# A change to a kernel

A Trainium2 kernel in raw Bass. Each change is traced through the code before it is run; then its result is given, and at the end why.

## The inputs

From the reference program:

~~~python
kernel_name = 'mk_macaron_d4_jaxref_r8_d9d932'
~~~

The reference program's inputs, by name, type and shape:

~~~text
L0_attn_x: float32 [4, 512, 128]
L0_attn_qkv_w: float32 [384, 128]
L0_attn_qkv_b: float32 [384]
L0_attn_proj_w: float32 [128, 128]
L0_attn_proj_b: float32 [128]
L0_attn_rel_pos_emb: float32 [255, 128]
L0_ffn_gate_w: float32 [8, 128]
L0_ffn_w1: float32 [8, 128, 512]
L0_ffn_b1: float32 [8, 512]
L0_ffn_w2: float32 [8, 512, 128]
L0_ffn_b2: float32 [8, 128]
L1_attn_Wq1: float32 [64, 128]
L1_attn_Wk1: float32 [64, 128]
L1_attn_Wq2: float32 [128, 128]
L1_attn_Wk2: float32 [128, 128]
L1_attn_Wv: float32 [128, 128]
L1_attn_Wo: float32 [128, 128]
L1_attn_bo: float32 [128]
L1_ffn_gate_weight: float32 [8, 128]
L1_ffn_w_gate: float32 [8, 64, 128]
L1_ffn_w_up: float32 [8, 64, 128]
L1_ffn_w_down: float32 [8, 128, 64]
L1_ffn_ws_gate: float32 [128, 128]
L1_ffn_ws_up: float32 [128, 128]
L1_ffn_ws_down: float32 [128, 128]
L2_attn_W_in: float32 [128, 256]
L2_attn_b_in: float32 [256]
L2_attn_W_out: float32 [128, 128]
L2_attn_b_out: float32 [128]
L2_ffn_w_gate: float32 [8, 128]
L2_ffn_w_in: float32 [8, 512, 128]
L2_ffn_w_out: float32 [8, 128, 512]
L3_attn_ln_gamma: float32 [128]
L3_attn_ln_beta: float32 [128]
L3_attn_W_qkv: float32 [384, 128]
L3_attn_b_qkv: float32 [384]
L3_attn_W_out: float32 [128, 128]
L3_attn_b_out: float32 [128]
L3_ffn_wg: float32 [128, 8]
L3_ffn_w1: float32 [8, 128, 512]
L3_ffn_b1: float32 [8, 512]
L3_ffn_w2: float32 [8, 512, 128]
L3_ffn_b2: float32 [8, 128]
~~~

## The kernel

This version passes the check below. Parts that the changes do not touch are left out, as marked.

~~~python
from contextlib import ExitStack
import concourse.bass as bass
from concourse import mybir
from concourse.bass import IndirectOffsetOnAxis
F32 = mybir.dt.float32
BF16 = mybir.dt.bfloat16
F16 = mybir.dt.float16
U32 = mybir.dt.uint32
ALU = mybir.AluOpType
ACT = mybir.ActivationFunctionType
AX = mybir.AxisListType.X
P = 128
B, T, D = 4, 512, 128
TOKENS = B * T
TILES = TOKENS // P
GROUP = T // P
E = 8
HID = 512
CH = HID // P
HEADS, HD = 16, 8
# ... lines 21 to 26 left out
def semaphores(g, name):
    def sem(n):
        g.spent.append((name, g.nc.alloc_semaphore(f"{name}_{n}")))
        return g.spent[-1][1]
    return sem
def clear_semaphores(g, kept=()):
# ... lines 33 to 38 stand in the diff
        self.rstd, self.xn = sem("ln_rstd"), sem("ln_rows")
        self.xnt_psum, self.xnt = sem("ln_rows_transposed"), sem("ln_columns")
        self.twice = twice
        self.gate = gate
        if gate is not None:
            self.logits_psum, self.logits = sem("ln_logits_psum"), sem("ln_logits")
        if twice:
            self.inner_var, self.affine = sem("ln_inner_var"), sem("ln_affine")
# ... lines 47 to 67 left out
def ln_rows(g, v, s, b, src=None):
    src = g.x if src is None else src
    v.wait_ge(s.rstd, b + 1)
    for i in range(GROUP * b, GROUP * (b + 1)):
        g.nc.vector.tensor_scalar(g.xn[:, i, 0:D], src[:, i, 0:D], g.moments[:, i, 0:1],
                                  g.rstd[:, i:i + 1], ALU.subtract, ALU.mult).then_inc(s.xn, 1)
class TwofoldNorm:
    def __init__(self, g, sb, s):
        self.g, self.s = g, s
        self.var, self.rstd = sb("ln_var_pair", [P, 2, TILES]), sb("ln_rstd_pair", [P, 2, TILES])
        self.factor, self.shift = sb("ln_factor", [P, TILES]), sb("ln_shift", [P, TILES])
# ... lines 79 to 88 left out
    def roots(self, pool, b):
# ... lines 90 to 92 left out
        g.nc.gpsimd.tensor_tensor(self.rstd[:, :, cols], self.var[:, :, cols],
                                  g.neg_half[:, None, cols].to_broadcast([P, 2, GROUP]), ALU.pow).then_inc(s.rstd, 1)
    def rows(self, v, b):
        g, nc, s, cols = self.g, self.g.nc, self.s, slice(GROUP * b, GROUP * (b + 1))
        v.wait_ge(s.rstd, b + 1)
        for i in range(GROUP * b, GROUP * (b + 1)):
            nc.vector.tensor_scalar(g.xn[:, i, 0:D], g.x[:, i, :], g.moments[:, i, 0:1], self.rstd[:, 1, i:i + 1],
                                    ALU.subtract, ALU.mult).then_inc(s.xn, 1)
# ... lines 101 to 103 left out
    def residual(self, act, b):
        g, s = self.g, self.s
        act.wait_ge(s.xn, GROUP * (b + 1))
# ... lines 107 to 110 left out
def ln_transpose(g, pe, s, b, bank, one_bank=False):
    pe.wait_ge(s.xn, GROUP * (b + 1))
    if one_bank and b >= 1:
        pe.wait_ge(s.xnt if s.gate is None else s.logits, b)
# ... lines 115 to 151 left out
def write_untaken(g, queue, mixtures):
    for n in mixtures:
        rows = g.dispatched[n]
        queue.dma_start(rows.rearrange("(p j) d -> p j d", p=P),
                        g.untaken[:, None, :].to_broadcast([P, rows.shape[0] // P, D + 1])).then_inc(g.untaken_written[n], 16)
def zero_returned(g, queue, half):
    rows = g.returned[half * TOKENS:(half + 1) * TOKENS, :]
    queue.dma_start(rows.rearrange("(p j) d -> p j d", p=P),
                    g.untaken[:, None, 0:D].to_broadcast([P, TILES, D])).then_inc(g.returned_zeroed, 16)
class Lead:
    def __init__(self, g, beside, routing):
        sem = semaphores(g, "setup")
        self.g, self.beside, self.routing = g, beside, routing
        self.loaded = [sem(f"x_loaded{b}") for b in range(B)]
        self.small_loaded, self.made, self.ident_made = sem("small_loaded"), sem("made"), sem("ident_made")
        self.masked, self.numbered = sem("masks"), sem("rows_numbered")
        self.ln = LayerNormSems(sem, gate=g.gates[:, 0, :])
        self.rank_bank = g.bank[4:8]
        self.steps = 0
    def sync(self, sp):
        g = self.g
        for b in range(B):
            sp.dma_start(g.x[:, GROUP * b:GROUP * (b + 1), :],
                         g.a["x"][b * T:(b + 1) * T, :].rearrange("(i p) d -> p i d", p=P)).then_inc(self.loaded[b], 16)
# ... lines 176 to 201 left out
    def scalar(self, act):
        g = self.g
        act.wait_ge(self.masked, 6)
        g.nc.scalar.copy(g.xn[:, :, D], g.token[:, 0:TILES]).then_inc(self.numbered, 1)
# ... lines 206 to 208 left out
    def vector(self, v):
        g, nc, ln, routing = self.g, self.g.nc, self.ln, self.routing
# ... lines 211 to 217 left out
        for b in range(B):
            v.wait_ge(self.loaded[b], 16)
# ... lines 220 to 224 left out
        for b in range(B + 1):
            if b < B:
                v.wait_ge(ln.logits, b + 1)
                routing.choose(v, 0, b)
            if b >= 1:
                routing.place(v, 0, GROUP * (b - 1), GROUP, self.rank_bank[b - 1])
        self.beside.sum_heads(v)
    def after(self, pool, ins):
# ... lines 233 to 239 stand in the diff
        pool.wait_ge(self.ident_made, 1)
        nc.gpsimd.affine_select(out=g.ident[:], in_=g.ident[:], compare_op=ALU.not_equal, fill=1.0,
                                base=0, pattern=[[-1, P]], channel_multiplier=1).then_inc(self.ident_made, 1)
        pool.wait_ge(self.ident_made, 2)
        after(nc.gpsimd.tensor_copy(g.identb[:], g.ident[:]))
        after(nc.gpsimd.tensor_copy(beside.identh[:], g.ident[:]))
        after(nc.gpsimd.memset(g.onesb[:], 1.0))
        after(nc.gpsimd.affine_select(out=g.beforeb[:], in_=g.onesb[:], compare_op=ALU.is_ge, fill=0.0,
                                      base=-1, pattern=[[1, P]], channel_multiplier=-1))
        after(nc.gpsimd.iota(g.token_i[:], pattern=[[P, 2 * TILES]], base=0, channel_multiplier=1))
        after(nc.gpsimd.tensor_copy(g.token[:], g.token_i[:]))
        for b in range(B):
# ... lines 252 to 258 stand in the diff
        for part in range(PARTS):
            after(nc.gpsimd.affine_select(out=chunks, in_=chunks, compare_op=ALU.not_equal, fill=1.0,
                                          base=-part * E, pattern=[[-2, E // 2], [-1, 2], [0, P // 2]], channel_multiplier=1))
        after(nc.gpsimd.memset(g.mask_kq[:], 0.0))
        after(nc.gpsimd.affine_select(out=g.mask_kq[:], in_=g.mask_kq[:], compare_op=ALU.is_ge, fill=MASKED,
                                      base=0, pattern=[[1, P]], channel_multiplier=-1))
        after(nc.gpsimd.memset(g.mask_qk[:], 0.0))
        after(nc.gpsimd.affine_select(out=g.mask_qk[:], in_=g.mask_qk[:], compare_op=ALU.is_ge, fill=MASKED,
                                      base=0, pattern=[[-1, P]], channel_multiplier=1))
        pool.wait_ge(self.routing.scattered, 16 * TILES)
        for part, unit in enumerate((RelativeBias.UNIT, 1.0)):
            for half in range(2):
                rows = slice(HALF * half, HALF * half + HALF)
                after(nc.gpsimd.affine_select(out=beside.flips[rows, part], in_=beside.flips[rows, part], compare_op=ALU.not_equal,
                                              fill=unit, base=1 - P, pattern=[[HALF, 2], [1, P]], channel_multiplier=1))
# ... lines 274 to 276 left out
def first_max_step(g, step, scores, best, work, onehot, tie):
    v, tiles = g.nc.vector, scores.shape[1]
    wide = [P, tiles, E]
# ... lines 280 to 288 left out
class Routing:
    CHOOSE, PLACE = 5, 7
    def __init__(self, g, ctx, name, n, choices, cap):
        sem = semaphores(g, name)
        sb = lambda n, shape, dt=F32: ctx.enter_context(g.nc.sbuf_tensor(f"{name}_{n}", shape, dt))
        self.g, self.choices, self.cap = g, choices, cap
        self.slots, self.dispatched, self.untaken_written = E * cap, g.dispatched[n], g.untaken_written[n]
        self.step, self.chosen, self.counted, self.taken, self.slots_ready, self.scattered = (sem(n) for n in (
            "routing_step", "chosen", "ranks_counted", "ranks_taken", "slots", "scattered"))
        self.steps = 0
        picks = choices * TILES
        self.best, self.tie = sb("best", [P, choices, TILES]), sb("expert_from_last", [P, choices, TILES])
# ... lines 301 to 306 stand in the diff
        self.steps += 1
        ins.then_inc(self.step, 1)
    def own_last(self, v):
        if self.steps:
            v.wait_ge(self.step, self.steps)
    def choose_step(self, v, step, c, b):
# ... lines 313 to 315 left out
        if step == 0 and c == 1:
            v.wait_ge(self.chosen, self.choices * b + 1)
# ... lines 318 to 329 left out
    def count(self, pe, b, bank):
        g, nc = self.g, self.g.nc
        pe.wait_ge(self.chosen, self.choices * b + 1)
# ... lines 333 to 356 left out
    def place_step(self, v, step, c, first, tiles, bank):
# ... lines 358 to 364 left out
        elif step == 1:
            v.wait_ge(self.chosen, self.choices * ((first + tiles) // GROUP - 1) + c + 1)
# ... lines 367 to 378 left out
        else:
            ops.tensor_scalar(self.scatter_i[:, mine], self.slot[:, mine], OUT_OF_BOUNDS, None, ALU.add
                              ).then_inc(self.slots_ready, 1)
# ... lines 382 to 400 stand in the diff
    sizes = [P] * full + [rest] * (rest > 0)
    nt = len(sizes)
    picks = choices * TILES
    tile_loads = 1 + (rest > 0)
    with ExitStack() as ctx:
        sem = semaphores(g, name)
        sb = lambda n, shape, dt=F32: ctx.enter_context(nc.sbuf_tensor(f"{name}_{n}", shape, dt))
        ln = None if last else LayerNormSems(sem, twice, gate)
        small_loaded = sem("biases_loaded")
        w_loaded = [sem("w_loaded0"), sem("w_loaded1")]
        d_loaded = [sem("slots_loaded0"), sem("slots_loaded1")]
        route, exp_in, exp_out = sem("route"), sem("exp_in"), sem("exp_out")
        dt_psum, dt_ready = sem("slots_transposed"), sem("slot_columns")
# ... lines 414 to 421 stand in the diff
        b2_sb = sb("b2", [P, E, D])
        w1_sb = [sb(f"w1_{i}", [P, HID]) for i in range(2)]
        w2_sb = [sb(f"w2_{i}", [P, CH, D]) for i in range(2)]
        d_sb = [sb(f"slots_{i}", [P, nt, D + 1]) for i in range(2)]
        dt_sb = [sb(f"slot_columns_{i}", [P, cap]) for i in range(2)]
        h_sb = [sb(f"hidden_{i}", [P, CH, cap]) for i in range(2)]
        o_sb = [sb(f"out_{i}", [P, nt, D]) for i in range(2)]
        slot_token = [sb(f"slot_tokens_{i}", [P, nt], U32) for i in range(2)]
# ... lines 430 to 441 left out
        o_bank = g.bank[6:8]
        last_bank = [g.bank[7], g.bank[6], g.bank[0], g.bank[1]]
        block = ctx.enter_context(nc.Block(no_gpsimd_drain=True))
        @block.sync
        def _(sp):
# ... lines 447 to 465 left out
            sp.wait_ge(routing.scattered, 16 * picks)
            for i in range(2):
                load_slots(i, i)
            if lead:
                zero_returned(g, sp, 0)
                prefetch.load(sp)
            for e in range(E - 2):
# ... lines 473 to 476 left out
                load_weights(e + 2, e % 2)
                if beside and e < beside.STEPS:
# ... lines 479 to 484 stand in the diff
                for c in range(choices):
                    at = c * TILES + GROUP * b
                    sp.dma_start(back[:, at:at + GROUP, :],
                                 g.returned[c * TOKENS + b * T:c * TOKENS + (b + 1) * T, :].rearrange("(j p) d -> p j d", p=P)
                                 ).then_inc(returned[b], 16)
            if follow:
                follow.first_operands(sp)
            if last:
                for b in range(B):
                    sp.wait_ge(added, choices * GROUP * (b + 1))
# ... lines 495 to 498 left out
        def _(pe):
# ... lines 500 to 505 left out
            pe.wait_ge(routing.taken, B + choices - 1)
# ... lines 507 to 525 left out
            def last_output(e, i):
                pe.wait_ge(h_ready, CH * (e + 1))
                for t, n in enumerate(sizes):
                    if t == 1:
                        pe.wait_ge(o_ready, e + 2)
                    for c in range(CH):
                        mm = nc.tensor.matmul(last_bank[t][0:n, 0:D],
# ... lines 533 to 538 stand in the diff
                    hidden(2 * k + i, i, k + 1)
                    turn_slots(2 * k + i + 1, 1 - i, k + 1 + i)
                    pe.wait_ge(o_ready, 2 * k + i + 1)
                    output(2 * k + i, i)
            for e in (E - 2, E - 1):
                hidden(e, e % 2, E // 2)
                if e == E - 2:
# ... lines 546 to 560 stand in the diff
        def _(act):
            if lead:
                lead.scalar(act)
            if choices == 2:
                nc.scalar.copy(xn2[:, :, 0:D], g.xn[:, :, 0:D])
                nc.scalar.copy(xn2[:, :, D], g.token[:, TILES:2 * TILES]).then_inc(numbered, 1)
            act.wait_ge(exp_in, 1)
            nc.scalar.activation(expd[:] if choices == 1 else expd[:, :, 0], expd[:] if choices == 1 else expd[:, :, 0],
# ... lines 569 to 573 left out
            def hidden(e, i):
                for c in range(CH):
                    act.wait_ge(h_psum, CH * e + c + 1)
                    nc.scalar.activation(h_sb[i][:, c, :], h_bank[c][:, 0:cap], ACT.Relu,
                                         bias=b1_sb[:, bass.ds(e * CH + c, 1)]).then_inc(h_ready, 1)
# ... lines 579 to 599 left out
        def _(v):
# ... lines 601 to 607 left out
            nc.vector.memset(g.spare[:], 0.0).then_inc(o_ready, 2)
# ... lines 609 to 630 left out
            for e in range(E):
# ... lines 632 to 634 left out
                if e >= 2:
                    v.wait_ge(stored[i], 16 * nt * (nth - 1))
# ... lines 637 to 640 left out
                if e == E - 1:
                    for t, m in enumerate(sizes):
                        v.wait_ge(o_psum, e + t + 1)
                        nc.vector.tensor_tensor(o_sb[i][0:m, t, :], last_bank[t][0:m, 0:D], b2_sb[0:m, e, :],
                                                ALU.add).then_inc(o_ready, 1)
# ... lines 646 to 650 left out
                nc.vector.tensor_tensor(o_sb[i][:, 0:full, :], o_bank[i][:, 0:full * D].rearrange("p (t d) -> p t d", d=D),
                                        b2_sb[:, e:e + 1, :].to_broadcast([P, full, D]), ALU.add).then_inc(o_ready, 1)
            def add_rows(b):
                v.wait_ge(returned[b], 16 * choices)
                for c in range(choices):
                    if c:
                        v.wait_ge(added, (choices * b + c) * GROUP)
# ... lines 658 to 661 left out
            for b in range(B + 1):
                if b < B:
                    add_rows(b)
                    if not last:
                        v.wait_ge(added, choices * GROUP * (b + 1))
# ... lines 667 to 670 left out
                if not last and 0 <= b - 1 < B:
                    if twice:
                        twofold.rows(v, b - 1)
                    else:
                        ln_rows(g, v, ln, b - 1)
# ... lines 676 to 687 stand in the diff
                    pool.wait_ge(o_ready, e + 3 + (t if e == E - 1 else 0))
                    nc.gpsimd.indirect_dma_start(
                        out=g.returned[0:choices * TOKENS, :],
                        out_offset=IndirectOffsetOnAxis(ap=slot_token[e % 2][0:m, t:t + 1], axis=0),
                        in_=o_sb[e % 2][0:m, t, :], in_offset=None,
                        bounds_check=choices * TOKENS - 1, oob_is_err=False).then_inc(stored[e % 2], 16)
                if follow and e < E - 1:
# ... lines 695 to 697 left out
            if not last:
                for b in range(B):
                    if twice:
                        twofold.roots(pool, b)
                    else:
                        ln_rstd(g, pool, ln, b)
                    if follow and b == 1:
# ... lines 705 to 726 stand in the diff
        denom = sb("denom", [P, TILES])
        combine = sb("combine", [P, TILES, E])
        combine_parts = sb("combine_parts", [P, TILES, P], BF16)
# ... lines 730 to 732 left out
        hid = sb("hid", [P, 2, chunks, T])
        xnt_bank, turn_bank = g.bank[0], g.bank[1]
        g_bank, u_bank = g.bank[2:4], g.bank[4:6]
        cb_bank, y_bank = g.bank[6], g.bank[7]
        units = [(b, c) for b in range(B) for c in range(chunks)]
# ... lines 738 to 746 stand in the diff
                write_untaken(g, sp, fill)
# ... lines 748 to 754 stand in the diff
                    pe.wait_ge(summed, b)
                for i in range(GROUP):
                    for c in range(chunks):
                        mm = nc.tensor.matmul(y_bank[:, i * D:(i + 1) * D], hid[:, b % 2, c, i * P:(i + 1) * P],
                                              wd_sb[:, c, :], start=(c == 0), stop=(c == chunks - 1))
                mm.then_inc(y_psum, 1)
            def gate_up(k):
                b, c = units[k]
                columns = xnt[:, b * T:(b + 1) * T]
                if k >= 2:
                    pe.wait_ge(silu_done, k - 1)
                    pe.wait_ge(gated, k - 1)
# ... lines 767 to 801 left out
        def _(act):
# ... lines 803 to 807 left out
            for k, (b, c) in enumerate(units):
                act.wait_ge(g_psum, k + 1)
                if k >= 2:
                    act.wait_ge(gated, k - 1)
# ... lines 812 to 824 left out
        def _(v):
# ... lines 826 to 847 left out
            def add(b):
                v.wait_ge(y_psum, b + 1)
                rows = g.x[:, GROUP * b:GROUP * (b + 1), :].rearrange("p t d -> p (t d)")
                nc.vector.scalar_tensor_tensor(rows, y_bank[:], 0.5, rows, ALU.mult, ALU.add).then_inc(summed, 1)
# ... lines 852 to 881 left out
        def _(pool):
            for b in range(B):
                ln_rstd(g, pool, ln, b)
class ExpertProducts:
    STEPS = 4
    def __init__(self, g, ctx, name, products):
        sem = semaphores(g, name)
        self.g, self.products = g, products
        self.loaded = [sem(f"loaded{i}") for i in range(2)]
        self.product, self.copied = sem("product"), sem("copied")
        self.w_in = ctx.enter_context(g.nc.sbuf_tensor(f"{name}_in", [P, 2, 4 * CH, D], F32))
        self.w_out = ctx.enter_context(g.nc.sbuf_tensor(f"{name}_out", [P, 2, 4 * CH, D], F32))
    def load(self, sp, e):
        a, i, pair = self.g.a, e // 2, slice(2 * CH * (e % 2), 2 * CH * (e % 2 + 1))
        rows = slice(2 * e * HID, 2 * (e + 1) * HID)
        for dst, src in ((self.w_in, a["l2_w_in"]), (self.w_out, a["l2_w_out"])):
            sp.dma_start(dst[:, i, pair, :], src[rows, :].rearrange("(c p) d -> p c d", p=P)).then_inc(self.loaded[i], 16)
    def multiply(self, pe, banks):
        for i in range(2):
            pe.wait_ge(self.loaded[i], 64)
            for e in range(4):
                for c in range(CH):
                    mm = self.g.nc.tensor.matmul(banks[i][:, e * D:(e + 1) * D], self.w_in[:, i, e * CH + c, :],
                                                 self.w_out[:, i, e * CH + c, :], start=(c == 0), stop=(c == CH - 1))
            mm.then_inc(self.product, 1)
    def copy(self, act, banks):
        for i in range(2):
            act.wait_ge(self.product, i + 1)
            self.g.nc.scalar.copy(self.products[:, i, :], banks[i][:]).then_inc(self.copied, 1)
def ffn2(g, name, products, gate=None, prefetch=None):
    nc, a = g.nc, g.a
    with ExitStack() as ctx:
        sem = semaphores(g, name)
        sb = lambda n, shape, dt=F32: ctx.enter_context(nc.sbuf_tensor(f"{name}_{n}", shape, dt))
# ... lines 916 to 945 left out
        def _(sp):
# ... lines 947 to 949 left out
        def _(pe):
            for k, (b, u) in enumerate(units):
# ... lines 952 to 956 left out
                at = k % len(order)
# ... lines 958 to 965 left out
        def _(act):
# ... lines 967 to 987 left out
        def _(v):
# ... lines 989 to 1006 left out
            sums, last = 0, {}
# ... lines 1008 to 1021 left out
            def add_shares(b):
                v.wait_ge(summed, b + 1)
                v.wait_ge(partial, (b + 1) * (sum(len(turn) for turn in by_dve) * GROUP))
                tiles = slice(GROUP * b, GROUP * b + len(by_act))
# ... lines 1026 to 1039 left out
        def _(pool):
# ... lines 1041 to 1047 left out
class RecurrenceWeights:
    def __init__(self, g, ctx):
        sb = lambda n, shape: ctx.enter_context(g.nc.sbuf_tensor(f"rec2_{n}", shape, F32))
        self.g, self.loaded = g, semaphores(g, "rec2")("weights_loaded")
        self.win, self.wout = sb("win", [P, 2 * D]), sb("wout", [P, D])
        self.bin, self.bout = sb("bin", [P, 2]), sb("bout", [P, D])
    def load(self, sp):
        a = self.g.a
        for dst, src in ((self.win, a["l2_win"]), (self.wout, a["l2_wout"]), (self.bin, a["l2_bin"]),
                         (self.bout, a["l2_bout"].partition_broadcast(P))):
            sp.dma_start(dst[:], src).then_inc(self.loaded, 16)
def recurrence2(g, name, weights, gate):
    nc, a = g.nc, g.a
    with ExitStack() as ctx:
        sem = semaphores(g, name)
        sb = lambda n, shape, dt=F32: ctx.enter_context(nc.sbuf_tensor(f"{name}_{n}", shape, dt))
        ln = LayerNormSems(sem, gate=gate)
        proj, sig, step = sem("projected"), sem("sigmoids"), sem("step")
        loaded, win, wout, bin_sb, bout = weights.loaded, weights.win, weights.wout, weights.bin, weights.bout
# ... lines 1067 to 1075 left out
        def _(pe):
# ... lines 1077 to 1105 left out
        def _(act):
# ... lines 1107 to 1122 left out
        def _(v):
# ... lines 1124 to 1128 left out
            def add(b):
                v.wait_ge(y_psum, b + 1)
                rows = g.x[:, GROUP * b:GROUP * (b + 1), :]
# ... lines 1132 to 1157 left out
        def _(pool):
            for b in range(B):
                ln_rstd(g, pool, ln, b)
GROUPS = 4
GH = HEADS // GROUPS
NG = B * GROUPS
RING = 4
# ... lines 1165 to 1168 left out
HALF = 64
# ... lines 1170 to 1178 left out
class RelativeBias:
    L = 3 * P
# ... lines 1181 to 1184 left out
    def __init__(self, g, ctx, name, kq, qk, flips):
        sem = semaphores(g, name)
        sb = lambda n, shape, dt=F32: ctx.enter_context(g.nc.sbuf_tensor(f"{name}_{n}", shape, dt))
        self.g, self.kq, self.qk, self.flips = g, kq, qk, flips
        self.loaded, self.summed, self.less_last, self.split, self.lines_filled = (sem(n) for n in (
            "loaded", "summed", "less_last", "split", "lines_filled"))
        self.turned, self.lined, self.stored, self.tiled = (sem(n) for n in (
            "turned", "lined", "lines_stored", "tiled"))
        self.tables = sb("tables", [P, 3, P])
        self.sums = sb("sums", [P, 3, HEADS])
        self.rest = sb("rest", [P, HEADS])
        self.parts = sb("parts", [P, 3, HEADS], F16)
        self.line = sb("line", [self.ROWS, self.L], F16)
        self.identh = sb("identh", [P, P], F16)
    def load(self, sp):
        a = self.g.a
        for k, src in enumerate((a["l0_rel"], a["l0_rel_back"], a["l0_rel"][P - 1, :].partition_broadcast(P))):
            sp.dma_start(self.tables[:, k, :], src).then_inc(self.loaded, 16)
# ... lines 1203 to 1236 left out
    def load_tiles(self, sp, step):
        half, chunk = divmod(step, 2)
        rows = slice(HALF * half, HALF * half + HALF)
        at = half * self.L + HALF * chunk
# ... lines 1241 to 1249 left out
class AttentionWeights:
    def __init__(self, g, ctx, kind):
        sb = lambda n, shape: ctx.enter_context(g.nc.sbuf_tensor(f"att{kind}_{n}", shape, F32))
        self.g, self.layer, self.projected_apart = g, f"l{kind}", kind != 1
        self.loaded = semaphores(g, f"att{kind}")("weights_loaded")
        self.wo, self.bo = sb("wo", [P, D]), sb("bo", [P, D])
        if self.projected_apart:
            self.wq, self.wk, self.wv = sb("wq", [P, P]), sb("wk", [P, P]), sb("wv", [P, P])
            self.bq, self.bk, self.bv = sb("bq", [P, 1]), sb("bk", [P, 1]), sb("bv", [P, D])
            self.loads = 16 * 8
        else:
            self.wqk = sb("wqk", [P, T])
            self.loads = 16 * 3
    def load(self, sp):
        part = lambda n: self.g.a[f"{self.layer}_{n}"]
        if self.projected_apart:
            pairs = [(self.wq, part("wq")), (self.wk, part("wk")), (self.wv, part("wv")), (self.bq, part("bq")),
                     (self.bk, part("bk")), (self.bv, part("bv").partition_broadcast(P))]
        else:
            pairs = [(self.wqk, part("wqk"))]
        for dst, src in pairs + [(self.wo, part("wo")), (self.bo, part("bo").partition_broadcast(P))]:
            sp.dma_start(dst[:], src).then_inc(self.loaded, 16)
class AttentionStart:
    def __init__(self, g, ctx, name, weights):
        sem = semaphores(g, name)
        sb = lambda n, shape, dt=F32: ctx.enter_context(g.nc.sbuf_tensor(f"{name}_{n}", shape, dt))
        self.g, self.weights, self.scale = g, weights, HD ** -0.5
        self.ones_placed, self.values_zeroed, self.q_scaled = sem("ones_placed"), sem("values_zeroed"), sem("query_bias_scaled")
        self.proj, self.taken, self.hi_ready, self.rem_ready, self.mid_ready, self.parts_ready = (sem(n) for n in (
            "projected", "projections_taken", "high_parts", "remainders", "middle_parts", "parts"))
        self.written, self.first_written = sem("terms_written"), sem("first_terms_written")
        self.op_loaded = [sem(f"operands{i}") for i in range(RING)]
        self.bq_scaled = sb("bq_scaled", [P, 1])
        self.rest, self.parts = sb("qk", [P, 2, T]), sb("parts", [P, 2, PARTS, T], BF16)
        self.q_op = sb("queries", [P, RING, GH // 2, T], BF16)
        self.k_op = sb("keys", [P, RING, GH // 2, T], BF16)
        self.values = sb("values", [P, 2, GROUP, HEADS, VW])
        self.op_loads = 4
    def scale_bias(self, v):
        v.wait_ge(self.weights.loaded, self.weights.loads)
        self.g.nc.vector.tensor_scalar(self.bq_scaled[:], self.weights.bq[:], self.scale, None, ALU.mult
                                       ).then_inc(self.q_scaled, 1)
    def place_ones(self, pool, i):
        for r in range(2):
            self.g.nc.gpsimd.memset(self.k_op[HALF * r + 32:HALF * (r + 1), i, :, :], -1.0).then_inc(self.ones_placed, 1)
# ... lines 1295 to 1306 left out
    def project(self, pe, ln, banks):
        pe.wait_ge(self.weights.loaded, self.weights.loads)
        pe.wait_ge(ln.xnt, 1)
        for w, bank in zip((self.weights.wq, self.weights.wk), banks):
# ... lines 1311 to 1314 left out
        for side, bias, scale in ((0, self.bq_scaled, self.scale), (1, self.weights.bk, 1.0)):
# ... lines 1316 to 1334 left out
    def write_side(self, sp, b, side, rows, done):
        dst = self.g.terms[b % 2][side]
        times = ((0, 0, 3), (3, 1, 2), (5, 2, 1)) if side == 0 else ((0, 0, 3), (3, 0, 2), (5, 0, 1))
        for at, part, n in times:
# ... lines 1339 to 1342 left out
            sp.dma_start(dst[at:at + n, rows, :].rearrange("j r t -> r j t"), src).then_inc(done, 16)
    def load_operands(self, sp, G):
        i, b, q = G % RING, G // GROUPS, G % GROUPS
        for r in range(2):
            for side, op in enumerate((self.q_op, self.k_op)):
                stored = self.g.terms[b % 2][side][:, GROUP_ROWS * q:GROUP_ROWS * (q + 1), :].rearrange(
                    "j (d p r) t -> r j d p t", d=HD, p=GH // 2)
                sp.dma_start(op[HALF * r:HALF * r + MAX_AT, i, :, :], stored[r]).then_inc(self.op_loaded[i], 16)
    def first_operands(self, sp):
        for side in range(2):
            sp.wait_ge(self.parts_ready, side + 1)
            self.write_side(sp, 0, side, slice(0, GROUP_ROWS), self.first_written)
# ... lines 1355 to 1363 stand in the diff
    scale = HD ** -0.5 if split else KR ** -0.5
    first_query = [P * s if causal else 0 for s in range(GROUP)]
    width = [T - f for f in first_query]
# ... lines 1367 to 1369 left out
    offset, unit_at, at = {}, [], 0
# ... lines 1371 to 1375 left out
    PAIRS = GH // 2
    X = PAIRS * U
    context_at = {1: 0, 2: 1, 4: 2, 5: 3} if causal else {x: x for x in range(X)}
    turn_at = {x: x for x in range(6)} if causal else {0: 0, 1: 1, 2: 2, 3: 3, 4: 4, 6: 5}
    with ExitStack() as ctx:
        sem = semaphores(g, name)
        sb = lambda n, shape, dt=F32: ctx.enter_context(nc.sbuf_tensor(f"{name}_{n}", shape, dt))
        if kind == 0:
            bias_kq, bias_qk, flips = bias
        ln = LayerNormSems(sem, gate=gate)
        loaded, wo, bo = weights.loaded, weights.wo, weights.bo
# ... lines 1387 to 1390 left out
        else:
# ... lines 1392 to 1394 left out
            op_loaded = [sem(f"operands{i}") for i in range(RING)]
# ... lines 1396 to 1399 left out
        cols_psum, probs_ready = sem("columns_pass"), sem("probs")
# ... lines 1401 to 1414 left out
        if split:
            wq, wk, wv, bq, bk, bv = weights.wq, weights.wk, weights.wv, weights.bq, weights.bk, weights.bv
            bq_scaled, q_scaled, rest, parts = begun.bq_scaled, begun.q_scaled, begun.rest, begun.parts
            q_op, k_op = begun.q_op, begun.k_op
            op_loads, max_loads = begun.op_loads, 8
        else:
            wqk = weights.wqk
            pj = sb("pj", [P, 2, GROUP, T])
# ... lines 1423 to 1429 stand in the diff
        rows_bank = lambda k: 2 * (k % 2)
        cols_bank = 4
        o_bank, misc_bank = g.bank[6], g.bank[7]
        block = ctx.enter_context(nc.Block(no_gpsimd_drain=True))
        def make_outer(engine, ops, G, side):
# ... lines 1435 to 1438 left out
            for t in range(GROUP):
# ... lines 1440 to 1443 left out
                wide = [P, R1, R2, GH]
# ... lines 1445 to 1449 left out
        def _(sp):
# ... lines 1451 to 1457 left out
            def write_parts(G):
                if G >= 2:
                    sp.wait_ge(op_loaded[(G - 2) % RING], 16 * op_loads * ((G - 2) // RING + 1))
# ... lines 1461 to 1464 left out
            def load_operands(G):
                i, b, q = G % RING, G // GROUPS, G % GROUPS
                if G >= RING:
                    sp.wait_ge(cols_psum, 2 * X * (G - RING + 1))
                else:
                    sp.wait_ge(ones_placed, (2 if split else 1) * (G + 1))
# ... lines 1471 to 1473 left out
                else:
# ... lines 1475 to 1477 left out
                    sp.dma_start(q_op[0:KR, i, 0, :, :], part(0, 0)).then_inc(op_loaded[i], 16)
                    sp.dma_start(q_op[KR:3 * KR, i, 0, :, :], stored[0][0:2 * KR]).then_inc(op_loaded[i], 16)
                    sp.dma_start(q_op[0:3 * KR, i, 1, :, :], stored[0][0:3 * KR]).then_inc(op_loaded[i], 16)
                    sp.dma_start(k_op[0:KR, i, 0, :, :], part(1, 2)).then_inc(op_loaded[i], 16)
                    sp.dma_start(k_op[KR:3 * KR, i, 0, :, :], stored[1][KR:3 * KR]).then_inc(op_loaded[i], 16)
                    sp.dma_start(k_op[0:3 * KR, i, 1, :, :], stored[1][0:3 * KR]).then_inc(op_loaded[i], 16)
            def load_maxima(G):
                sp.wait_ge(max_turned, G + 1)
                i = G % RING
                for quarter in range(4):
                    queries = lambda rows: rows.rearrange("k p (t a c) -> k p t a c", t=GROUP, a=4)[:, :, :, quarter, :]
                    if split:
                        for r in range(2):
                            at = 32 * quarter + GH * r
                            sp.dma_start(queries(q_op[HALF * r + MAX_AT:HALF * r + K_ROWS, i, :, :]),
                                         max_t[at:at + GH, G % 2, :]).then_inc(max_loaded[G % 2], 16)
                    else:
# ... lines 1495 to 1500 stand in the diff
                if 0 <= n + 1 < NG:
                    load_maxima(n + 1)
                if not split and 0 <= n + 4 < NG:
# ... lines 1504 to 1509 stand in the diff
        def _(pe):
            misc_last, other_last = [], []
            def bank_free(last, *reader):
                for s, value in last:
                    pe.wait_ge(s, value)
                last[:] = [reader]
# ... lines 1516 to 1535 left out
            def rows_bias(G, p, u):
                k, c0, pair = G * X + p * U + u, 0, PAIRS * (G % GROUPS) + p
                for t in row_units[u]:
                    w = keys_seen[t]
                    near = min(2 * P, w) if kind == 0 else P
# ... lines 1541 to 1554 left out
            def columns_unit(G, p, u, r):
# ... lines 1556 to 1572 left out
                if kind == 3:
                    mm.then_inc(cols_psum, 1)
            def columns_bias(G, p, u):
                c0, pair = 0, PAIRS * (G % GROUPS) + p
                for s in units[u]:
                    w, last = min(2 * P, width[s]), s == units[u][-1]
                    for n in range(BIAS_PARTS):
                        for chunk in range(2):
                            for r in range(2):
# ... lines 1582 to 1586 left out
                                if end:
                                    mm.then_inc(cols_psum, 1)
                    c0 += width[s]
            def columns_mask(r, u):
# ... lines 1591 to 1595 left out
                mm.then_inc(cols_psum, 1)
            def context_half(G, x):
                s, half = divmod(x, 2)
                if half == 0:
                    pe.wait_ge(probs_ready, 2 * (X * G + U + s + 1))
# ... lines 1601 to 1756 left out
        def _(act):
# ... lines 1758 to 1856 left out
        def _(v):
# ... lines 1858 to 1989 left out
        def _(pool):
# ... lines 1991 to 2019 left out
            def add_bias(b):
                rows = g.x[:, GROUP * b:GROUP * (b + 1), :]
                if b == 0:
                    pool.wait_ge(loaded, weights.loads)
                nc.gpsimd.tensor_tensor(rows, rows, bo[:, None, :].to_broadcast([P, GROUP, D]), ALU.add).then_inc(biased, 1)
            if not split:
                for i in range(RING):
                    nc.gpsimd.memset(k_op[MAX_AT1:P, i, 1, :, :], -1.0).then_inc(ones_placed, 1)
# ... lines 2028 to 2065 left out
class Shared:
    def __init__(self, nc, a, out):
        sb = lambda n, shape, dt=F32: nc.alloc_sbuf_tensor(n, shape, dt)
# ... lines 2069 to 2072 left out
        self.xn = sb("normalised_rows", [P, TILES, D + 1])
# ... lines 2074 to 2087 left out
        self.identb = sb("identb", [P, P], BF16)
# ... lines 2089 to 2096 left out
        self.bank = [self.psum[:, i, :] for i in range(8)]
# ... lines 2098 to 2100 left out
        self.dispatched = [nc.dram_tensor(f"dispatched{n}", (slots, D + 1), F32).ap()
# ... lines 2102 to 2105 left out
def program(nc, a, out, wanted=range(12)):
    g = Shared(nc, a, out)
    gate = [g.gates[:, layer, :] for layer in range(4)]
# ... lines 2109 to 2115 stand in the diff
                weights = AttentionWeights(g, ctx, 0)
                bias_kq = ctx.enter_context(nc.sbuf_tensor("bias_kq", [P, HEADS // 2, 2, BIAS_PARTS, 2 * P], F16))
                bias_qk = ctx.enter_context(nc.sbuf_tensor("bias_qk", [P, HEADS // 2, 2, 2 * P], F16))
                flips = ctx.enter_context(nc.sbuf_tensor("flips", [P, 2, 2, P], F16))
                begun = AttentionStart(g, ctx, "att0", weights)
                with ExitStack() as beside:
                    bias = RelativeBias(g, beside, "bias", bias_kq, bias_qk, flips)
                    mixture("moe0_0", "l0", first, 0, beside=bias, prefetch=weights, follow=begun, lead=Lead(g, bias, first))
# ... lines 2124 to 2136 stand in the diff
            ffn2(g, "ffn2_0", products, prefetch=weights)
            recurrence2(g, "rec2", weights, gate[2])
        ffn2(g, "ffn2_1", products, gate[3])
    clear_semaphores(g)
    with ExitStack() as routes:
        first, second = route(routes, 2, "route3_0", 2, CAP3), route(routes, 3, "route3_1", 2, CAP3)
        with ExitStack() as ctx:
            weights = AttentionWeights(g, ctx, 3)
            begun = AttentionStart(g, ctx, "att3", weights)
# ... lines 2146 to 2163 left out
    for layer, w, bias, wo, bo in (("l0", "L0_attn_qkv_w", "L0_attn_qkv_b", "L0_attn_proj_w", "L0_attn_proj_b"),
                                   ("l3", "L3_attn_W_qkv", "L3_attn_b_qkv", "L3_attn_W_out", "L3_attn_b_out")):
# ... lines 2166 to 2198 left out
~~~

## The check

Each version is built for the chip and then run in the instruction-level simulator with its race detector on. The run must end, and the outputs must be finite and agree with the reference within bounds. A version can fail by a data race, a semaphore race, a deadlock, NaN or inf, wrong values, a read of memory that it has not written, or a refusal by the build. The simulator fills memory that was never written with NaN and refuses most reads of bytes that still belong to an earlier tile.

## Change 1, to the kernel above

~~~diff
--- before.py
+++ after.py
@@ -33,6 +33,9 @@
     g.nc.clear_and_free_semaphores([s for name, s in g.spent if name not in kept])
     g.nc.all_engine_barrier(sem_only=True)
     g.spent[:] = [(name, s) for name, s in g.spent if name in kept]
+def keep_clock(g, pe, bank, times):
+    for _ in range(times):
+        g.nc.tensor.matmul(bank[:], g.identb[:], g.identb[:, None, :].to_broadcast([P, GROUP, P]), start=True, stop=True)
 class LayerNormSems:
     def __init__(self, sem, twice=False, gate=None):
         self.stats, self.moments, self.var_eps = sem("ln_stats"), sem("ln_moments"), sem("ln_var_eps")
@@ -233,7 +236,7 @@
         self.steps += 1
         ins.then_inc(self.masked, 1)
         pool.wait_ge(self.masked, self.steps)
-    def gpsimd(self, pool):
+    def gpsimd(self, pool, near):
         g, nc, beside = self.g, self.g.nc, self.beside
         after = lambda ins: self.after(pool, ins)
         nc.gpsimd.memset(g.ident[:], 0.0).then_inc(self.ident_made, 1)
@@ -252,7 +255,7 @@
             ln_rstd(g, pool, self.ln, b)
         pool.wait_ge(self.numbered, 1)
         for b in range(B):
-            self.routing.scatter(pool, 0, GROUP * b, GROUP, g.xn)
+            self.routing.scatter(pool, 0, GROUP * b, GROUP, g.xn, near if b == B - 1 else None)
         after(nc.gpsimd.memset(beside.flips[:], 0.0))
         after(nc.gpsimd.memset(g.expert_selector[:], 0.0))
         chunks = g.expert_selector[:].rearrange("p c (h r) -> p c h r", h=2)
@@ -301,6 +304,7 @@
         self.hot = sb("onehot", [P, choices, TILES, E], BF16)
         self.work, self.rest = sb("route_work", [P, GROUP, E]), sb("rest_logits", [P, GROUP, E])
         self.product = sb("rank_products", [P, TILES, E])
+        self.spot = sb("spot", [P, 1])
         self.base, self.rank, self.keep = sb("base", [P, picks]), sb("rank", [P, picks]), sb("keep", [P, picks])
         self.slot, self.scatter_i = sb("slot", [P, picks]), sb("scatter_i", [P, picks], U32)
     def mark(self, ins):
@@ -382,19 +386,21 @@
     def place(self, v, c, first, tiles, bank):
         for step in range(self.PLACE):
             self.place_step(v, step, c, first, tiles, bank)
-    def scatter(self, pool, c, first, tiles, rows):
+    def scatter(self, pool, c, first, tiles, rows, near=None):
         if c == 0 and first == 0:
             pool.wait_ge(self.untaken_written, 16)
         pool.wait_ge(self.slots_ready, (first + tiles) // GROUP + c)
         for k in range(first, first + tiles):
             at = c * TILES + k
+            if near and k == first + tiles - GROUP:
+                self.g.nc.gpsimd.memset(self.spot[:], 0.0).then_inc(near, 1)
             self.g.nc.gpsimd.indirect_dma_start(
                 out=self.dispatched[0:self.slots, :],
                 out_offset=IndirectOffsetOnAxis(ap=self.scatter_i[:, at:at + 1], axis=0),
                 in_=rows[:, k, :], in_offset=None,
                 bounds_check=self.slots - 1, oob_is_err=False).then_inc(self.scattered, 16)
 def moe_capacity(g, name, routing, routed, w1, b1, w2, b2, last=False, twice=False, gate=None, beside=None, prefetch=None,
-                 products=None, follow=None, lead=None):
+                 products=None, follow=None, lead=None, later=None):
     nc = g.nc
     choices, cap, dispatched = routing.choices, routing.cap, routing.dispatched
     full, rest = cap // P, cap % P
@@ -414,8 +420,10 @@
         h_psum, h_ready = sem("hidden_psum"), sem("hidden")
         o_psum, o_ready = sem("out_psum"), sem("out_rows")
         stored = [sem("stored0"), sem("stored1")]
+        near = sem("last_scatters_begun")
         numbered, numbers_ready, added = sem("rows_numbered"), sem("slot_tokens"), sem("added")
         x_stored = sem("x_stored") if last else None
+        later_loaded = sem("next_weights_loaded") if later else None
         returned = [sem(f"rows_returned{b}") for b in range(B)]
         xn2 = sb("second_rows", [P, TILES, D + 1]) if choices == 2 else None
         b1_sb = sb("b1", [P, E * CH])
@@ -479,6 +487,8 @@
                     beside.load_tiles(sp, e)
                 if products and e < products.STEPS:
                     products.load(sp, e)
+            if later:
+                later.load(sp, later_loaded)
             for i in range(2):
                 sp.wait_ge(stored[i], 16 * nt * (E // 2))
             for b in range(B):
@@ -533,6 +543,8 @@
                                               h_sb[i][:, c, t * P:t * P + n], w2_sb[i][:, c, :],
                                               start=(c == 0), stop=(c == CH - 1))
                     mm.then_inc(o_psum, 1)
+            pe.wait_ge(near, 1)
+            keep_clock(g, pe, o_bank[1], 20)
             turn_slots(0, 0, 1)
             with pe.Fori(0, E // 2 - 1) as k:
                 for i in range(2):
@@ -546,15 +558,26 @@
                     turn_slots(E - 1, 1, E // 2)
                 pe.wait_ge(o_ready, e + 1)
                 (output if e == E - 2 else last_output)(e, e % 2)
+            if later:
+                pe.wait_ge(later_loaded, 48)
             if products:
                 pe.wait_ge(dt_ready, E)
                 pe.wait_ge(o_ready, E + 1 + nt)
                 products.multiply(pe, xnt_bank)
             if follow:
+                keep_clock(g, pe, g.bank[2], 54 if choices == 2 else 38)
+            if not last:
+                pe.wait_ge(returned[0], 16 * choices)
+                keep_clock(g, pe, g.bank[2], 14)
+            if follow:
                 ln_transpose(g, pe, ln, 0, g.bank[2])
                 follow.project(pe, ln, o_bank)
                 for b in range(1, B):
+                    if b >= 2:
+                        keep_clock(g, pe, g.bank[2 + b], 8)
                     ln_transpose(g, pe, ln, b, g.bank[2 + b])
+                pe.wait_ge(o_ready, E + 1 + nt)
+                keep_clock(g, pe, last_bank[2], 14)
             elif not last:
                 ln_transpose_and_logits(g, pe, ln, range(B), lambda b: g.bank[2 + b])
         @block.scalar
@@ -676,12 +699,12 @@
         @block.gpsimd
         def _(pool):
             if lead:
-                lead.gpsimd(pool)
+                lead.gpsimd(pool, near)
             for b in to_route:
-                routing.scatter(pool, 0, GROUP * b, GROUP, g.xn)
+                routing.scatter(pool, 0, GROUP * b, GROUP, g.xn, near if choices == 1 and b == B - 1 else None)
             if choices == 2:
                 pool.wait_ge(numbered, 1)
-                routing.scatter(pool, 1, 0, TILES, xn2)
+                routing.scatter(pool, 1, 0, TILES, xn2, near)
             pool.wait_ge(g.returned_zeroed, 16 * choices)
             for e in range(E):
                 for t, m in enumerate(sizes):
@@ -705,22 +728,31 @@
                         follow.remainders(pool)
                     if follow and b == 2:
                         follow.low(pool)
-def ffn1(g, name, gate=None, prefetch=None, fill=()):
+FFN_CHUNKS = 5
+class GatedWeights:
+    def __init__(self, g, queries):
+        self.g, at = g, FFN_CHUNKS * P
+        room = queries[:, 0, :, :, :].rearrange("p s j t -> p (s j t)").bitcast(F32)
+        self.wg, self.wu = room[:, 0:at], room[:, at:2 * at]
+        self.wd = room[:, 2 * at:3 * at].rearrange("p (c d) -> p c d", d=D)
+    def load(self, sp, loaded):
+        a = self.g.a
+        sp.dma_start(self.wg, a["l1_gate_w"]).then_inc(loaded, 16)
+        sp.dma_start(self.wu, a["l1_up_w"]).then_inc(loaded, 16)
+        sp.dma_start(self.wd, a["l1_down_w"].rearrange("(c p) d -> p c d", p=P)).then_inc(loaded, 16)
+def ffn1(g, name, weights, gate=None, prefetch=None, fill=()):
     nc, a = g.nc, g.a
-    routed, chunks = 4, 5
-    wide = chunks * P
+    routed, chunks = 4, FFN_CHUNKS
     with ExitStack() as ctx:
         sem = semaphores(g, name)
         sb = lambda n, shape, dt=F32: ctx.enter_context(nc.sbuf_tensor(f"{name}_{n}", shape, dt))
         ln = LayerNormSems(sem, gate=gate)
-        loaded = sem("weights_loaded")
         scores_done, route = sem("scores_done"), sem("route")
         weights_ready, turned, columns_ready = sem("combine_ready"), sem("combine_turned"), sem("combine_columns")
         g_psum, u_psum, cb_psum, y_psum = sem("gate_psum"), sem("up_psum"), sem("combine_psum"), sem("y_psum")
         silu_done, gated, hidden, summed = sem("silu_done"), sem("gated"), sem("hidden"), sem("summed")
         xnt = g.xnt
-        wg_sb, wu_sb = sb("wg", [P, wide]), sb("wu", [P, wide])
-        wd_sb = sb("wd", [P, chunks, D])
+        wg_sb, wu_sb, wd_sb = weights.wg, weights.wu, weights.wd
         scores, others, work = (sb(n, [P, TILES, E]) for n in ("scores", "others", "work"))
         best = sb("best", [P, 2, TILES])
         onehot = sb("onehot", [P, 2, TILES, E])
@@ -738,9 +770,6 @@
         block = ctx.enter_context(nc.Block(no_gpsimd_drain=True))
         @block.sync
         def _(sp):
-            sp.dma_start(wg_sb[:], a["l1_gate_w"]).then_inc(loaded, 16)
-            sp.dma_start(wu_sb[:], a["l1_up_w"]).then_inc(loaded, 16)
-            sp.dma_start(wd_sb[:], a["l1_down_w"].rearrange("(c p) d -> p c d", p=P)).then_inc(loaded, 16)
             if prefetch:
                 prefetch.load(sp)
             if fill:
@@ -748,7 +777,6 @@
                 zero_returned(g, sp, 1)
         @block.tensor
         def _(pe):
-            pe.wait_ge(loaded, 48)
             def down(b):
                 pe.wait_ge(hidden, chunks * (b + 1))
                 if b >= 1:
@@ -1355,9 +1383,10 @@
         sp.wait_ge(self.ones_placed, 2)
         sp.wait_ge(self.first_written, 16 * 6)
         self.load_operands(sp, 0)
+    def other_rows(self, sp):
         for side in range(2):
             self.write_side(sp, 0, side, slice(GROUP_ROWS, P), self.written)
-def attention(g, name, kind, weights, gate, bias=None, routing=None, begun=None):
+def attention(g, name, kind, weights, gate, bias=None, routing=None, begun=None, queries=None, later=None):
     nc, a = g.nc, g.a
     causal = kind != 3
     split = kind != 1
@@ -1423,7 +1452,8 @@
             outer = sb("outer", [P, 2, 2, GROUP, P])
             rest = sb("rest", [P, 2, 2, T])
             parts = sb("parts", [P, 2, 2, PARTS, T], BF16)
-            q_op, k_op = sb("queries", [P, RING, 2, GH, T], BF16), sb("keys", [P, RING, 2, GH, T], BF16)
+            q_op, k_op = queries, sb("keys", [P, RING, 2, GH, T], BF16)
+            later_loaded = sem("next_weights_loaded")
             op_loads, max_loads = 6, 4
             outer_ready = [sem("outer_products_q"), sem("outer_products_k")]
             outer_psum, outer_taken = sem("outer_products_turned"), sem("outer_products_taken")
@@ -1495,6 +1525,8 @@
                         at = 32 * quarter
                         sp.dma_start(queries(q_op[MAX_AT1:K_ROWS1, i, 1, :, :]),
                                      max_t[at:at + MAX_PARTS * GH, G % 2, :]).then_inc(max_loaded[G % 2], 16)
+            if split:
+                begun.other_rows(sp)
             for n, b, q in slots():
                 if (1 if split else 0) <= n + 3 < NG:
                     load_operands(n + 3)
@@ -1504,6 +1536,10 @@
                     write_parts(n + 4)
                 if split and q == 0 and 1 <= b + 1 < B:
                     write_terms(b + 1)
+            if later:
+                sp.wait_ge(cols_psum, 2 * X * (NG - RING + 1))
+                later.load(sp, later_loaded)
+                sp.wait_ge(later_loaded, 48)
             for k in range(2):
                 sp.wait_ge(max_loaded[k], 16 * max_loads * (NG // 2))
         @block.tensor
@@ -2109,7 +2145,10 @@
     route = lambda ctx, n, name, choices, cap: Routing(g, ctx, name, n, choices, cap)
     mixture = lambda name, layer, routing, routed, **more: moe_capacity(
         g, name, routing, routed, a[layer + "_w1"], a[layer + "_b1"], a[layer + "_w2"], a[layer + "_b2"], **more)
-    with nc.sbuf_tensor("products2", [P, 2, 4 * D], F32) as products:
+    with ExitStack() as held:
+        products = held.enter_context(nc.sbuf_tensor("products2", [P, 2, 4 * D], F32))
+        queries1 = held.enter_context(nc.sbuf_tensor("att1_queries", [P, RING, 2, GH, T], BF16))
+        gated = GatedWeights(g, queries1)
         with ExitStack() as routes:
             first, second = route(routes, 0, "route0_0", 1, CAP0), route(routes, 1, "route0_1", 1, CAP0)
             with ExitStack() as ctx:
@@ -2124,13 +2163,14 @@
                 clear_semaphores(g, ("att0", "route0_1"))
                 attention(g, "att0", 0, weights, gate[0], (bias_kq, bias_qk, flips), routing=second, begun=begun)
             with ExitStack() as ctx:
-                mixture("moe0_1", "l0", second, B - 1, gate=gate[1], products=ExpertProducts(g, ctx, "products2", products))
+                mixture("moe0_1", "l0", second, B - 1, gate=gate[1], products=ExpertProducts(g, ctx, "products2", products),
+                        later=gated)
         clear_semaphores(g)
         with ExitStack() as ctx:
             weights = AttentionWeights(g, ctx, 1)
-            ffn1(g, "ffn1_0", prefetch=weights)
-            attention(g, "att1", 1, weights, gate[1])
-        ffn1(g, "ffn1_1", gate[2], fill=(2, 3))
+            ffn1(g, "ffn1_0", gated, prefetch=weights)
+            attention(g, "att1", 1, weights, gate[1], queries=queries1, later=gated)
+        ffn1(g, "ffn1_1", gated, gate[2], fill=(2, 3))
         clear_semaphores(g)
         with ExitStack() as ctx:
             weights = RecurrenceWeights(g, ctx)
~~~

### Trace

1. Hunks in order.
- `keep_clock` is new: `times` matmuls of `g.identb` into one whole bank.
- `Lead.gpsimd` takes `near` and hands it to the last `scatter` only.
- `Routing` gains `spot` [P, 1]. `scatter` puts a Pool memset with `then_inc(near, 1)` before the last four scatters.
- `moe_capacity` gains `near`, `later`, `later_loaded`, and on SP `later.load`. On PE it gains a wait on `near` with 20 matmuls into `o_bank[1]`, a wait for 48, a wait on `returned[0]`, and matmuls into banks 2, 4, 5 and `last_bank[2]`.
- `GatedWeights` places the FFN weights in slot 0 of `queries1`. `ffn1` loses its own tiles, loads, `loaded` and the PE wait.
- `first_operands` loses the rest of its writes to `other_rows`, called in `attention`'s SP stream.
- `attention` kind 1 takes `queries` as `q_op` and loads the later weights at its end.
- `program` holds `queries1` beside `products`.

2. Is the `keep_clock` operand set legal? The stationary operand is `identb` [P, 128] in bf16. The moving operand is `identb[:, None, :]` broadcast to [P, 4, 128], 512 columns. The output is a bank of 512 fp32, 2 KiB, exactly one bank, the limit the Trainium skill's page on PSUM gives. Both inputs are SBUF bf16. `start=True` makes every matmul overwrite. `identb` is written by `after(nc.gpsimd.tensor_copy(g.identb[:], g.ident[:]))`, and Pool waits on `masked` there, long before `near`. PE waits on `near`, so the first read is ordered. Later mixtures come after block ends.

3. Does `near` arrive exactly once in each mixture?
- Lead: the loop passes `near` only at b = 3, first = 12, tiles = 4. `k == 12 + 4 - 4 = 12` holds at the first trip only: one increment.
- `moe0_1`: routed is B - 1. If `to_route` starts there it is b = 3, again k = 12. The definition of `to_route` is left out.
- `choices == 2`: the loop passes None, and the second call has first 0, tiles 16, so k = 12 hits once.
Pool reaches the memset after `untaken_written`, `slots_ready`, and `numbered` where used. None needs PE work placed after the new wait: ranks are counted before `pe.wait_ge(routing.taken, B + choices - 1)`. No cycle is seen. `spot` is written once per Routing and never read.

4. Who could still read bank 7 when the 20 matmuls start? In the lead, `rank_bank = g.bank[4:8]`, so VectorE reads bank 7 when placing group 3. The place's last step increments `slots_ready`, Pool waits for that before the memset, and PE waits for the memset. The chain VectorE, Pool, PE orders these reads. In `moe0_1` and layer 3, the last place also feeds `slots_ready`. One use stays unprinted: lines 507 to 525 of PE and the banks of `RelativeBias`'s line turning. Those banks cannot be judged here. After the matmuls only PE touches bank 7 until output 1, in PE order.

5. Bank 2 after the experts. `last_output` waits `h_ready >= CH * E = 32`, so ScalarE's Relu reads of the hidden banks are complete whichever banks they are. `last_bank` is 7, 6, 0, 1, so bank 2 is not awaiting VectorE. The 54 or 38 and then 14 matmuls precede `ln_transpose(..., g.bank[2])` in PE order. In the loop, b = 1 has none, b = 2 writes bank 4 and b = 3 bank 5, each before its own transpose into that bank. `follow.project` uses banks 6 and 7. No reader of 4 or 5 is pending at that point.

6. The final 14 go to `last_bank[2]`, bank 0. The count: 2 from the spare memset, 7 from e = 0..6, nt from the last expert, total 9 + nt. The wait is `E + 1 + nt` = 9 + nt, so it is met and covers the VectorE read of bank 0. Slot-column copies out of the early banks were waited for before `hidden(7)`. The next user is the next block.

7. Can `pe.wait_ge(returned[0], 16 * choices)` hang? SP loads `returned` after `stored`, which follows `o_ready` and the last output matmuls, all earlier on PE. SP's new `later.load` ahead of it has no wait in it. Two engines waiting on one semaphore adds no ambiguity, and the value equals the full total: full completion.

8. Size of the `queries1` alias. One slot is 2·4·512 bf16 = 8192 B = 2048 fp32. The weights take 3·640 = 1920 fp32, and the slice ends at 1920. `wd` is 640 columns viewed as 5 × 128. The bitcast starts at offset 0 of the tensor, a whole number of 4-byte words. The whole tensor is 4·8192 = 32 KiB held longer. `attention` kind 1 had it already; layer 0 gains it, and so do both `ffn1` calls and layer 2. The visible large layer 0 tiles (bias tiles, operands, weights, expert tiles, products) come far under the 208 KiB the skill's SBUF page gives, though the total cannot be formed.

9. First load of the weights. SP issues three DMAs of 16 each in `moe0_1` to bytes no one used before. PE waits 48, the full sum, before the block ends, so `ffn1_0` reads in PE order. The semaphore is cleared only after that, in `clear_semaphores(g)`. The removed `pe.wait_ge(loaded, 48)` is thus replaced, and only PE is seen to read these weights in the printed lines.

10. `attention` 1 overwrites slot 0 at G = 0, in a block after `ffn1_0`'s. Old `att1` tiles reused freed `ffn1` space on the same ordering, which no printed line spells out. At the end, slot 0 serves G = 0, 4, 8, 12. The wait is `2 * X * (16 - 4 + 1)` = 26X, the total when columns of G = 0..12 are finished, the same expression `load_operands` uses for a G of 16. Row passes and the maxima DMA of G = 12 feed its columns pass, so they are earlier. G = 13..15 use slots 1 to 3. Then `sp.wait_ge(later_loaded, 48)` holds SP to the end, and `ffn1_1` follows the block. Kinds 0 and 3 have `later` None, so the undefined name is not reached.

11. Moving `other_rows`. Could a reader of `written` be starved, or `parts` be rewritten too soon? SP issues these six DMAs before the slot loop, so before `load_operands(1)`, the first to need rows outside group 0. `parts_ready` was already waited for both sides in the earlier block. The increments total 96 as before. The old version also left them outstanding across the block, so rewriting `parts` for b = 1 had to be gated inside `attention`; that wait is in left-out lines. The att0 semaphores survive through `("att0", "route0_1")`; layer 3's calls are not printed.

12. Names: `wide` is gone from `ffn1` while `chunks` stays; any other use would sit in left-out lines. Semaphores grow by one or two per mixture, and drop in `ffn1`.

13. Weighing: no printed line yields a certain fault. The riskiest new access is the weight load over slot 0 in `att1`, closed by `sp.wait_ge(cols_psum, 2 * X * (NG - RING + 1))`. Residual risk sits in the unprinted use of bank 7 before the 20 matmuls and in the gate on `parts`; either would be a race. The forecast is a pass.

Verdict before the run: it passes the check (chance of passing: 77 in 100).

### Result

The version passed the check.

## Why change 1 passed

A near version deadlocked:

~~~text
DeadlockException: Deadlock detected!
simulate(): machine quiescent with 58 timeline(s) still parked — deadlock:
  core 0 I-1161: parked on SemWait { wait: SyncWait { sync_type: semaphore, id: 180, ant_name: Some("moe0_0_out_rows"), wait_mode: sem_ge_imm, wait_value: Some(3), wait_reg: None }, receive_overhead_ns: 8 }
  core 0 I-261: parked on SemWait { wait: SyncWait { sync_type: semaphore, id: 183, ant_name: Some("moe0_0_last_scatters_begun"), wait_mode: sem_ge_imm, wait_value: Some(1), wait_reg: None }, receive_overhead_ns: 29 }
~~~

From that version to this one:

~~~diff
--- before.py
+++ after.py
@@ -237,5 +237,5 @@
         ins.then_inc(self.masked, 1)
         pool.wait_ge(self.masked, self.steps)
-    def gpsimd(self, pool):
+    def gpsimd(self, pool, near):
         g, nc, beside = self.g, self.g.nc, self.beside
         after = lambda ins: self.after(pool, ins)
@@ -256,5 +256,5 @@
         pool.wait_ge(self.numbered, 1)
         for b in range(B):
-            self.routing.scatter(pool, 0, GROUP * b, GROUP, g.xn)
+            self.routing.scatter(pool, 0, GROUP * b, GROUP, g.xn, near if b == B - 1 else None)
         after(nc.gpsimd.memset(beside.flips[:], 0.0))
         after(nc.gpsimd.memset(g.expert_selector[:], 0.0))
@@ -700,5 +700,5 @@
         def _(pool):
             if lead:
-                lead.gpsimd(pool)
+                lead.gpsimd(pool, near)
             for b in to_route:
                 routing.scatter(pool, 0, GROUP * b, GROUP, g.xn, near if choices == 1 and b == B - 1 else None)
@@ -1384,4 +1384,5 @@
         sp.wait_ge(self.first_written, 16 * 6)
         self.load_operands(sp, 0)
+    def other_rows(self, sp):
         for side in range(2):
             self.write_side(sp, 0, side, slice(GROUP_ROWS, P), self.written)
@@ -1525,4 +1526,6 @@
                         sp.dma_start(queries(q_op[MAX_AT1:K_ROWS1, i, 1, :, :]),
                                      max_t[at:at + MAX_PARTS * GH, G % 2, :]).then_inc(max_loaded[G % 2], 16)
+            if split:
+                begun.other_rows(sp)
             for n, b, q in slots():
                 if (1 if split else 0) <= n + 3 < NG:
~~~

The change puts `pe.wait_ge(near, 1)` ahead of `turn_slots(0, 0, 1)` in every mixture, so each one must increment its own `near`. The easiest to miss is `moe0_0`: its scatters are issued inside `Lead.gpsimd`, apart from the visible `to_route` loop. `lead.gpsimd(pool, near)` and `near if b == B - 1 else None` carry the semaphore there. At b = 3, first is 12 and tiles 4, so `k == first + tiles - GROUP` holds once, at k = 12, and the memset on `spot` increments it.

The near version called `lead.gpsimd(pool)` and `scatter` without `near`; that is the whole difference on this path. Its message parks I-261 on `moe0_0_last_scatters_begun` for 1, which is the tensor queue's wait, and I-1161 on `moe0_0_out_rows` for 3. The latter is `pool.wait_ge(o_ready, e + 3 ...)` at e = 0: the memset of `g.spare` gives 2, and the third increment needs an expert output from the stopped tensor queue. So the `to_route` loop incremented nothing in `moe0_0`.

The rule comes from the code and the message: a wait needs an increment on the path actually taken. Pool also reaches that memset without needing matmuls behind the wait; ranks are taken before, at `pe.wait_ge(routing.taken, B + choices - 1)`.

The trace in hindsight. The forecast was right. Step 3 decided it: it followed the lead call, found one increment at k = 12, and checked that nothing Pool waits for lies behind the new wait. Steps 3, 4, 6, 11 and 12 rested in part on left-out lines: `to_route`, the bias banks, the slot-column copies, the gate on `parts`, and uses of `wide`. Step 5 did not ask whether `xnt_bank` in `moe0_1` includes bank 2, which the 14 matmuls overwrite after `products.multiply`; its definition is not printed. The pass settles that every `near` is incremented, that the build accepts the version, and that the simulator's detector reports no race at bank 7, bank 2 or `parts`. It settles nothing about a chip run.

To carry over. When a wait on a new semaphore is added to code shared by several variants, trace the increment in each one, above all where a helper such as `Lead.gpsimd` issues the work in place of the visible loop. Check also that the incrementing engine can get there without work queued behind the wait.
